# A change to a kernel

A Trainium2 kernel in raw Bass. Each change is traced through the code before it is run; then its result is given, and at the end why.

## The inputs

From the reference program:

~~~python
kernel_name = 'mk_gnn_ffn_d4_gnn_r64_41c606'
~~~

The reference program's inputs, by name, type and shape:

~~~text
x: float32 [128, 512]
src: int32 [2048]
dst: int32 [2048]
edge_weight: float32 [2048]
L0_gnn_emb_1: float32 [512, 128]
L0_gnn_emb_2: float32 [512, 128]
L0_gnn_alpha_p: float32 [1]
L0_gnn_beta_p: float32 [1]
L0_ffn_Wg: float32 [512, 8]
L0_ffn_W1: float32 [8, 512, 1024]
L0_ffn_b1: float32 [8, 1024]
L0_ffn_W2: float32 [8, 1024, 512]
L0_ffn_b2: float32 [8, 512]
L1_gnn_eps: float32 []
L1_gnn_W1: float32 [512, 512]
L1_gnn_b1: float32 [512]
L1_gnn_W2: float32 [512, 512]
L1_gnn_b2: float32 [512]
L1_gnn_gamma: float32 [512]
L1_gnn_beta: float32 [512]
L1_ffn_Wr: float32 [512, 8]
L1_ffn_br: float32 [8]
L1_ffn_W1: float32 [8, 512, 32]
L1_ffn_b1: float32 [8, 32]
L1_ffn_W2: float32 [8, 32, 512]
L1_ffn_b2: float32 [8, 512]
L2_gnn_gate_W: float32 [512, 4]
L2_gnn_gate_b: float32 [4]
L2_gnn_Wl: float32 [4, 2, 512, 512]
L2_gnn_bl: float32 [4, 2, 512]
L2_gnn_Wr: float32 [4, 2, 512, 512]
L2_ffn_rw: float32 [7, 512]
L2_ffn_rb: float32 [7]
L2_ffn_w1: float32 [8, 512, 2048]
L2_ffn_b1: float32 [8, 2048]
L2_ffn_w2: float32 [8, 2048, 512]
L2_ffn_b2: float32 [8, 512]
L3_gnn_Wq: float32 [512, 512]
L3_gnn_Wk: float32 [512, 512]
L3_gnn_Wv: float32 [512, 512]
L3_gnn_Wo: float32 [512, 512]
L3_gnn_ln1_g: float32 [512]
L3_gnn_ln1_b: float32 [512]
L3_gnn_ln2_g: float32 [512]
L3_gnn_ln2_b: float32 [512]
L3_gnn_W1: float32 [512, 32]
L3_gnn_b1: float32 [32]
L3_gnn_W2: float32 [32, 512]
L3_gnn_b2: float32 [512]
L3_ffn_gate_w: float32 [8, 512]
L3_ffn_w1: float32 [8, 1024, 512]
L3_ffn_w2: float32 [8, 512, 1024]
L3_ffn_sg_gate: float32 [1024, 512]
L3_ffn_sg_up: float32 [1024, 512]
L3_ffn_sg_down: float32 [512, 1024]
~~~

## The kernel

This version passes the check below. Parts that the changes do not touch are left out, as marked.

~~~python
from contextlib import ExitStack
import concourse.bass as bass
from concourse import mybir
P = 128
D = 512
KC = D // P
NE = 2048
EC = NE // P
# ... lines 9 to 19 stand in the diff
HEADS = 8
DK = D // HEADS
H1 = 32
LN_EPS = 1e-5
MASKED = -1e30
# ... lines 25 to 29 left out
AX_X = mybir.AxisListType.X
G_L0F = 0
G_L1G = G_L0F + 32
G_L2G = G_L1G + 2
G_L2F = G_L2G + 16
G_L3G = G_L2F + 64
# ... lines 36 to 48 stand in the diff
        if s < 2:
            return self.g0 + s
# ... lines 51 to 58 stand in the diff
    return 16 * (g // RAW_SLOTS + 1)
NORMED = ["l0g", "l0f", "l1g", "l1g_out", "l1f", "l2g", "l2f", "l3g", "l3g_mid", "l3g_out", "l3f"]
# ... lines 61 to 73 left out
def nth(stage, tag):
    return STAGES[stage].index(tag) + 1
# ... lines 76 to 81 left out
def gnn_ffn_kernel(nc, A, out):
    with ExitStack() as ctx:
        def sb(name, shape, dt=F32):
            return ctx.enter_context(nc.sbuf_tensor(name, shape, dt))
# ... lines 86 to 88 left out
        def sm(name):
            if name not in named:
                named[name] = ctx.enter_context(nc.semaphore("s_" + name))
            return named[name]
        raw = sb("raw", [P, RAW_SLOTS, KC, D])
        w_hi = sb("w_hi", [P, SPLIT_SLOTS, KC, D], F32R)
        w_lo = sb("w_lo", [P, SPLIT_SLOTS, KC, D], F32R)
        X = sb("X", [P, D])
        XN = sb("XN", [P, D])
        XT = sb("XT", [P, KC, P])
        x_hi = sb("x_hi", [P, KC, P], F32R)
        x_lo = sb("x_lo", [P, KC, P], F32R)
        h = sb("h", [P, 2, D])
        hT_hi = sb("hT_hi", [P, 2, KC, P], F32R)
        hT_lo = sb("hT_lo", [P, 2, KC, P], F32R)
# ... lines 104 to 107 left out
        scratch = sb("scratch", [P, 4 * D])
# ... lines 109 to 113 left out
        sel_all = sb("sel_all", [P, E8, P], F32R)
        iota_t = sb("iota_t", [P, P])
        ident = sb("ident", [P, P])
        c_sd = sb("c_sd", [P, P])
# ... lines 118 to 124 stand in the diff
        ends_i = sb("ends_i", [P, 3, EC], I32)
        ends = sb("ends", [P, 2, EC])
# ... lines 127 to 135 left out
        scal = sb("scal", [P, 3])
        ab = sb("ab", [P, 2])
        gates = sb("gates", [P, 16])
        gT = sb("gT", [E8, P])
        row = sb("row", [P, 8, E8])
        st = sb("st", [P, 6])
        mv = sb("mv", [P, 2])
# ... lines 143 to 148 stand in the diff
        edge_weight = ends_i[:, 2].bitcast(F32)
        weight_hot = affine[:].rearrange("p c n -> p (c n)").rearrange("p (k n) -> p k n", n=P)
# ... lines 151 to 157 stand in the diff
        weighted = side[:].rearrange("p c n -> p (c n)")
        values = scratch[:, 2 * D:2 * D + HEADS * (DK + 1)].rearrange("p (h d) -> p h d", d=DK + 1)
        pre = [bank("pre0"), bank("pre1")]
        tp = bank("tp")
        y = [bank("y0"), bank("y1")]
# ... lines 163 to 168 stand in the diff
        chunk_done = sm("chunk_done")
# ... lines 170 to 174 left out
        widened = sm("widened")
        bias_seeded = sm("bias_seeded")
        dve_link = sm("dve_link")
        def wait_rounded(engine, g, quarters=4, it=None):
            engine.wait_ge(w_hi_ready, at(4 * g + quarters, 32, it))
        def wait_split(engine, g, quarters=4, it=None):
# ... lines 181 to 248 left out
        def _(pool):
            n = [0]
            def link(ins):
                n[0] += 1
                ins.then_inc(sm("pool_link"), 1)
                pool.wait_ge(sm("pool_link"), n[0])
            link(pool.memset(ident[:], 0.0))
# ... lines 256 to 267 stand in the diff
            link(pool.memset(tri[:], 1.0))
            link(pool.affine_select(out=tri[:], in_=tri[:], compare_op=ALU.is_gt, fill=0.0, base=0,
                                    pattern=[[1, E8], [-1, E8]], channel_multiplier=0))
# ... lines 271 to 273 left out
            link(pool.affine_select(out=half[:, 0:1], in_=half[:, 0:1], compare_op=ALU.is_gt, fill=0.0, base=-7,
                                    pattern=[[0, 1]], channel_multiplier=1))
            pool.affine_select(out=half[:, 1:2], in_=half[:, 1:2], compare_op=ALU.is_gt, fill=-1.0, base=8,
                               pattern=[[0, 1]], channel_multiplier=-1).then_inc(sm("half"), 1)
            def widen(pipe, s):
                e, part = divmod(s, pipe.U if pipe.U == 4 else 2)
                bias_row = l0_bias_row(e) if pipe is L0F else l2_bias_row(e)
                n = pipe.widened + s - WIDE_SLOTS
                if n > 0:
                    pool.wait_ge(widened, n)
# ... lines 284 to 300 stand in the diff
                        pool.wait_ge(sm("l0_bias_in"), 16 * (E8 - WIDE_SLOTS // 2))
                    else:
                        pool.wait_ge(sm("l2_bias_in"), 16 * (E8 - WIDE_SLOTS // 4))
                    pool.wait_ge(sm("rstd"), nth("rstd", tag))
# ... lines 305 to 309 left out
        def _(act):
# ... lines 311 to 314 left out
            def round_chunk(g, it=None):
                if g >= CHUNKS:
                    return
                if g >= SPLIT_SLOTS or it is not None:
                    act.wait_ge(chunk_done, at(g - SPLIT_SLOTS + 1, 8, it))
                act.wait_ge(landed[g % RAW_SLOTS], at(arrived(g), 16, it))
                act.activation(w_hi[:, g % SPLIT_SLOTS], raw[:, g % RAW_SLOTS], ACT.Copy).then_inc(w_hi_ready, 4)
            def round_half(g, first):
                if first == 0:
                    act.wait_ge(chunk_done, g - SPLIT_SLOTS + 1)
                    act.wait_ge(landed[g % RAW_SLOTS], arrived(g))
                part = slice(first, first + 2)
                act.activation(w_hi[:, g % SPLIT_SLOTS, part], raw[:, g % RAW_SLOTS, part], ACT.Copy).then_inc(
                    w_hi_ready, 2)
# ... lines 329 to 331 left out
            def plain_x(tag, ready):
                for part in range(2):
                    act.wait_ge(sm(ready), half_of(ready, tag, part))
                    copy_turned(part, XT).then_inc(sm("xt32"), 1)
            def round_x(tag, plain):
                for part in range(2):
                    act.wait_ge(sm("xt"), half_of("xt", tag, part))
                    copy_turned(part, x_hi).then_inc(sm("xhi"), 1)
                if plain:
                    plain_x(tag, "xlo")
            def round_turned(ready, bank_ap, dst, done):
                act.wait_ge(sm(ready), 1)
                act.activation(dst, bank_ap[:].rearrange("p (c n) -> p c n", n=P), ACT.Copy).then_inc(sm(done), 1)
            def round_halves(ready, dst, done):
                for part in range(2):
                    act.wait_ge(sm(ready), part + 1)
                    copy_turned(part, dst).then_inc(sm(done), 1)
# ... lines 349 to 355 stand in the diff
                            round_chunk(g + AHEAD, it)
                        g += 1
                    if pipe.lead and s == 1:
                        round_chunk(g + AHEAD)
                    if 1 <= s <= pipe.n:
                        high_turned(s, it)
                    if s < pipe.n:
                        activate(s, it)
                    if s >= 2:
# ... lines 365 to 371 stand in the diff
                    act.activation(h[:, s % 2], pre[s % 2][:], pipe.act).then_inc(
                        sm("gate_ready") if s < pipe.lead else h_ready, 1)
                def high_turned(s, it=None):
                    act.wait_ge(h_turned, at(pipe.turned + s, 4, it))
                    act.activation(hT_hi[:, (s - 1) % 2], tp[:].rearrange("p (c n) -> p c n", n=P),
                                   ACT.Copy).then_inc(hT_hi_ready, 1)
                for s in range(4):
                    step(s)
                loops = pipe.loops() - (1 if pipe.biased is not None else 0)
                with act.Fori(0, loops) as it:
                    for s in range(4, 8):
                        step(s, it)
                for s in range(4 + 4 * loops, pipe.n + 2):
                    step(s)
# ... lines 386 to 389 left out
            def seed_bias(pipe, s, it=None):
# ... lines 391 to 394 left out
                else:
                    act.wait_ge(widened, at(pipe.widened + s - WIDE_SLOTS + 1, 4, it))
                act.activation(pre[s % 2][:], bias_wide[:, s % WIDE_SLOTS], ACT.Copy).then_inc(bias_seeded, 1)
            def weigh_hots(ks):
                for k in ks:
# ... lines 400 to 428 stand in the diff
            act.wait_ge(sm("bias_zero"), 1)
            act.wait_ge(sm("half"), 1)
            act.wait_ge(sm("bl_in"), 32)
            act.activation(bias_hl[0:16, :], l2g_raw, ACT.Copy).then_inc(sm("bias_hi"), 1)
            act.activation(l2g_raw, l2g_raw, ACT.Copy, scale=half[:, 0:1]).then_inc(sm("bias_hi"), 1)
# ... lines 434 to 438 left out
            for cols in COL_HALVES:
                act.activation(h[:, 0, cols], pre[0][:, cols], ACT.Relu).then_inc(sm("l1g_h"), 1)
            round_halves("l1g_hT", hT_hi[:, 0], "l1g_hThi")
            round_chunk(G_L1G + 2)
            round_chunk(G_L1G + 3)
# ... lines 444 to 449 stand in the diff
                small(l2_bias_row(e), A["L2_ffn_b1"][e:e + 1, :], "l2_bias_in")
            small(b2[0:E8, :], A["L2_ffn_b2"], "b2_l2")
            round_x("l2g", True)
# ... lines 453 to 458 left out
            for s in range(E4 + 2):
# ... lines 460 to 473 left out
                if s >= 2:
# ... lines 475 to 480 left out
                    act.activation(weighted[:, (s % 2) * D:(s % 2 + 1) * D], y[s % 2][:], ACT.Relu,
                                   scale=gates[:, s - 2:s - 1]).then_inc(sm("l2g_out"), 1)
# ... lines 483 to 485 left out
            def leaf_sigmoid():
                act.wait_ge(sm("l2f_tree"), 1)
                act.activation(row[:, 1, 0:7], row[:, 0, 0:7], ACT.Sigmoid).then_inc(sm("l2f_p"), 1)
# ... lines 489 to 495 stand in the diff
                small(affine[:, i], A[name].partition_broadcast(P), "affine_l3")
            small(b2[0:32, :], A["L3_gnn_W2"], "l3_small_in")
            small(b2[32:33, :], A["L3_gnn_b2"].rearrange("(a n) -> a n", a=1), "l3_small_in")
            round_chunk(G_L3G + 2)
# ... lines 500 to 508 stand in the diff
                act.wait_ge(sm("l3g_centred"), p + 1)
                act.activation(scratch[:, p * D:p * D + D], scratch[:, p * D:p * D + D], ACT.Exp).then_inc(
# ... lines 511 to 513 left out
            act.wait_ge(chunk_done, G_L3G + 3)
            act.wait_ge(sm("l3g_scores"), 1)
            act.activation(values[:, :, 0:DK], y[0][:].rearrange("p (h d) -> p h d", d=DK), ACT.Copy).then_inc(
# ... lines 517 to 537 stand in the diff
                wait_rounded(pe, g, 4, it)
                for i, (xs, ws, k) in enumerate(passes):
                    if high is not None and i in (0, KC // 2):
                        pe.wait_ge(high[0], high[1] + i // (KC // 2))
                    if i == KC:
# ... lines 543 to 548 stand in the diff
            def turn(dst, src, done, n=KC):
                for c in range(n):
                    last = pe.transpose(dst[:, c * P:(c + 1) * P], src[:, c * P:(c + 1) * P], ident[:])
                last.then_inc(done, 1)
            def turn_half(src, part, done):
                for c in range(2):
                    col = (2 * part + c) * P
                    last = pe.transpose(turned[part][:, c * P:(c + 1) * P], src[:, col:col + P], ident[:])
                last.then_inc(done, 1)
            def keep_clock(n):
                for _ in range(n):
                    pe.transpose(wt[1][:, 0:P], ident[:], ident[:])
# ... lines 561 to 577 left out
            def pipeline(pipe, router, seeded, between=None):
                def step(s, it=None):
# ... lines 580 to 582 left out
                    if s == 0:
                        high = (sm("xhi"), half_of("xhi", pipe.tag, 0))
                        low = (sm("xlo"), half_of("xlo", pipe.tag, 1))
                    if s < pipe.lead:
                        product(g, pre[s % 2][:], x_hi, x_lo, True, True, low=low, high=high)
                        if s == 0:
                            router()
                        product(g + 1, y[s % 2][:], x_hi, x_lo, True, True)
                    elif s < pipe.n:
# ... lines 592 to 600 stand in the diff
                    if 1 <= s <= pipe.n:
                        if s - 1 < pipe.lead:
# ... lines 603 to 626 left out
            def weighted_edges(ks):
                for k in ks:
                    pe.wait_ge(sm("src_ready"), k + 1)
                    pe.wait_ge(sm("weight_ready"), k + 1)
                    pe.matmul(y[0][:, 0:P], src_hot[:, k], weight_hot[:, k], start=k == 0,
                              stop=k == EC - 1).then_inc(sm("weighed"), 1)
            def counted_edges(ks):
                for k in ks:
# ... lines 635 to 643 stand in the diff
                for c in range(KC):
# ... lines 645 to 658 stand in the diff
            pe.wait_ge(sm("l0g_aTs"), 1)
            pe.matmul(tp[:, 0:P], mat_a[:], mat_b[:], start=True, stop=True).then_inc(sm("l0g_a2"), 1)
# ... lines 661 to 665 left out
            pe.matmul(wt[1][:, 0:P], agg2[:], mat_1[:], start=False, stop=True).then_inc(sm("l0g_m3"), 1)
            pe.matmul(y[0][:, 0:P], diag[:], mat_b[:], start=True, stop=False)
# ... lines 668 to 679 stand in the diff
                    pe.transpose(ms[:, 0:P], c_sd[:], ident[:]).then_inc(sm("c_dsT"), 1)
            turn_x("l0f")
# ... lines 682 to 732 left out
            for s in range(E4 + 2):
# ... lines 734 to 754 left out
                if s >= 2:
# ... lines 756 to 763 left out
                    product(g + 1, y[s % 2][:], aggT_hi[:, agg_slot(s - 2)], aggT_lo[:, agg_slot(s - 2)], False, True,
                            low=(sm("l2g_agg_lo"), s - 1))
# ... lines 766 to 769 left out
            turn_x("l3g")
            product(G_L3G, pre[0][:], x_hi, x_lo, True, True, low=(sm("xlo"), half_of("xlo", "l3g", 1)),
                    high=(sm("xhi"), half_of("xhi", "l3g", 0)))
# ... lines 773 to 790 stand in the diff
                    i = 4 * p + j
                    last = pe.transpose((tp, y[1])[p][:, j * P:(j + 1) * P], scratch[:, i * P:(i + 1) * P], ident[:])
                last.then_inc(sm("l3g_pT"), 1)
# ... lines 794 to 805 left out
            pe.wait_ge(sm("l3g_ones"), 1)
# ... lines 807 to 817 stand in the diff
                turn_half(h[:, 1], part, sm("l3g_midT"))
            pe.wait_ge(sm("l3_small_in"), 64)
            for c in range(KC):
                if c % 2 == 0:
                    pe.wait_ge(sm("l3g_midTs"), c // 2 + 1)
                last = pe.matmul(ms[0:32, 0:P], l3w1[:, c], XT[:, c], start=c == 0, stop=c == KC - 1)
# ... lines 824 to 833 left out
        def _(dve):
            n = [0]
            def link(ins):
                n[0] += 1
                ins.then_inc(dve_link, 1)
                dve.wait_ge(dve_link, n[0])
            def chunks4(ap):
                return ap[:].rearrange("p (c n) -> p c n", n=P)
# ... lines 842 to 847 stand in the diff
                                                op1=ALU.mult)
            def times_rstd_plus(dst, src, add):
                return dve.scalar_tensor_tensor(out=dst, in0=src, scalar=rstd[:, 1:2], in1=add, op0=ALU.mult,
# ... lines 851 to 867 left out
            def low_halves(ready, hi, lo, done):
                for part in range(2):
                    dve.wait_ge(sm(ready), part + 1)
                    low_half(part, hi, lo).then_inc(sm(done), 1)
# ... lines 872 to 881 stand in the diff
                i = g % SPLIT_SLOTS
                wait_rounded(dve, g, 4, it)
                dve.tensor_tensor(w_lo[:, i], raw[:, g % RAW_SLOTS], w_hi[:, i].bitcast(F32),
                                  ALU.subtract).then_inc(w_lo_ready, 4)
            def split_part(g, first, n):
                wait_rounded(dve, g, first + n)
                part = slice(first, first + n)
                dve.tensor_tensor(w_lo[:, g % SPLIT_SLOTS, part], raw[:, g % RAW_SLOTS, part],
                                  w_hi[:, g % SPLIT_SLOTS, part].bitcast(F32), ALU.subtract).then_inc(w_lo_ready, n)
# ... lines 891 to 901 left out
            def logits_in(tag, E, bias=None):
                dve.wait_ge(sm("logits"), nth("logits", tag))
                if bias is None:
                    link(dve.tensor_copy(row[:, 0, 0:E], ms[:, 0:E]))
                else:
                    return dve.tensor_tensor(row[:, 0, 0:E], ms[:, 0:E], rbias[:, bias, 0:E], ALU.add)
            def negative_max(tag, E):
                link(dve.reduce_max(row[:, 7, 2:3], row[:, 0, 0:E], AX_X))
                dve.tensor_scalar(row[:, 7, 0:1], row[:, 7, 2:3], -1.0, None, ALU.mult).then_inc(sm("max"), 1)
            def softmax_top(tag, E, k):
                dve.wait_ge(sm("exp"), nth("exp", tag))
                link(dve.reciprocal(row[:, 7, 3:4], row[:, 7, 1:2]))
                link(dve.tensor_scalar(row[:, 2, 0:E], row[:, 1, 0:E], row[:, 7, 3:4], None, ALU.mult))
                top(row[:, 2, 0:E], E, k, row[:, 2, 0:E], gates[:, 0:E]).then_inc(sm("gates"), 1)
# ... lines 916 to 922 stand in the diff
                        router()
# ... lines 924 to 929 left out
                    if 1 <= s <= pipe.n:
                        dve.wait_ge(hT_hi_ready, at(pipe.turned + s, 4, it))
                        dve.tensor_tensor(hT_lo[:, (s - 1) % 2], chunks4(tp), hT_hi[:, (s - 1) % 2].bitcast(F32),
                                          ALU.subtract).then_inc(hT_lo_ready, 1)
                    if s < pipe.lead:
                        dve.wait_ge(sm("gate_ready"), s + 1)
                        dve.wait_ge(chunk_done, pipe.chunk(s) + 2)
# ... lines 937 to 942 stand in the diff
                        split_chunk(g + AHEAD, it)
                    if s == 3 and seeded:
                        dve.wait_ge(sm("seed"), nth("seed", pipe.tag))
                        dve.tensor_tensor(X[:], X[:], wt[0][:], ALU.add).then_inc(y_summed, 1)
# ... lines 947 to 1002 left out
            dve.tensor_copy(mat_b[:], ms[:, 0:P]).then_inc(sm("l0g_aTs"), 1)
            dve.wait_ge(sm("l0g_diag"), 1)
            dve.tensor_tensor(mat_1[:], mat_a[:], diag[:], ALU.add).then_inc(sm("l0g_m1"), 1)
            dve.wait_ge(sm("l0g_a2"), 1)
# ... lines 1007 to 1023 stand in the diff
                    link(dve.tensor_scalar(row[:, 3, 3:4], scal[:, 2:3], 1.0, None, ALU.add))
                    dve.wait_ge(sm("c_dsT"), 1)
# ... lines 1026 to 1036 stand in the diff
            split_chunk(G_L1G)
            low_x("l1g")
# ... lines 1039 to 1050 left out
            dve.wait_ge(chunk_done, G_L1G + 2)
            statistics("l1g_out", pre[1][:])
            link(centre_scale("l1g_out", XN[:], pre[1][:], affine[:, 0]))
# ... lines 1054 to 1060 stand in the diff
            dve.wait_ge(sm("gates"), nth("gates", "l1f"))
            dve.wait_ge(sm("l1f_pre"), 1)
            dve.scalar_tensor_tensor(out=h[:, 0, 0:256].rearrange("p (e n) -> p e n", n=H1),
                                     in0=pre[0][:, 0:256].rearrange("p (e n) -> p e n", n=H1), scalar=0.0,
# ... lines 1065 to 1081 stand in the diff
                dve.wait_ge(sm("l2g_agg_hi"), s)
                dve.tensor_tensor(aggT_lo[:, agg_slot(s - 1)], chunks4(wt[0]), aggT_hi[:, agg_slot(s - 1)].bitcast(F32),
                                  ALU.subtract).then_inc(sm("l2g_agg_lo"), 1)
            g = G_L2G
            for s in range(E4 + 2):
# ... lines 1087 to 1100 left out
                if s >= 2:
# ... lines 1102 to 1107 left out
                    dve.tensor_tensor(X[:], X[:], weighted[:, (s % 2) * D:(s % 2 + 1) * D], ALU.add).then_inc(
                        sm("l2g_summed"), 1)
                    g += 2
                if 1 <= s <= E4 and s != 3:
# ... lines 1112 to 1121 stand in the diff
                link(dve.tensor_copy(row[:, 3, 0:1], q[:, 0:1]))
                link(dve.tensor_copy(row[:, 3, 1:2], p[:, 0:1]))
                for width, (a, b) in ((2, (3, 4)), (4, (4, None))):
# ... lines 1125 to 1128 left out
                    last = dve.tensor_tensor(nxt[:, :, 1], leaf, p[:, width - 1:2 * width - 1], ALU.mult)
                    if b is None:
# ... lines 1131 to 1154 stand in the diff
                dve.wait_ge(sm("l3g_pT"), p + 1)
                dve.tensor_tensor(side[:, 2 * p:2 * p + 2].rearrange("p c n -> p (c n)").rearrange(
                    "p (c n) -> p c n", n=P), chunks4((tp, y[1])[p]), c_sd[:].unsqueeze(1).broadcast_to([P, 4, P]),
                    ALU.mult).then_inc(sm("l3g_pTs"), 1)
            for p in range(2):
                hs = slice(4 * p, 4 * p + 4)
                dve.wait_ge(sm("l3g_av"), p + 1)
# ... lines 1162 to 1173 stand in the diff
            dve.wait_ge(sm("affine_l3"), 64)
            link(centre_scale("l3g_mid", h[:, 1], h[:, 1], affine[:, 0]))
            dve.wait_ge(sm("rstd"), nth("rstd", "l3g_mid"))
# ... lines 1177 to 1196 stand in the diff
                negative_max("l3f", E8)
                dve.wait_ge(sm("exp"), nth("exp", "l3f"))
# ... lines 1199 to 1209 left out
def _in_order(ups, downs, lead=0):
# ... lines 1211 to 1263 left out
~~~

## The check

Each version is built for the chip and then run in the instruction-level simulator with its race detector on. The run must end, and the outputs must be finite and agree with the reference within bounds. A version can fail by a data race, a semaphore race, a deadlock, NaN or inf, wrong values, a read of memory that it has not written, or a refusal by the build. The simulator fills memory that was never written with NaN and refuses most reads of bytes that still belong to an earlier tile.

## Change 1, to the kernel above

~~~diff
--- before.py
+++ after.py
@@ -9,11 +9,11 @@
 RAW_SLOTS = 8
 SPLIT_SLOTS = 4
 WIDE_SLOTS = 4
-BRIDGE = {"l0g": 0, "l0f": 0, "l1g": 20, "l1f": 37, "l2g": 23, "l2f": 30, "l3g": 28, "l3f": 14}
+BRIDGE = {"l0g": 14, "l0f": 0, "l1g": 20, "l1f": 37, "l2g": 23, "l2f": 30, "l3g": 28, "l3f": 14}
 BRIDGE_L3G_OUT = (15, 33)
 HOT_GROUP = 4
-HOTS_AHEAD = 2
-COUNTS_AHEAD = 5
+HOTS_AHEAD = 10
+COUNTS_AHEAD = 12
 AHEAD = 2
 E8 = 8
 E4 = 4
@@ -36,13 +36,13 @@
 G_L3F = G_L3G + 4
 CHUNKS = G_L3F + 38
 class Pipe:
-    def __init__(self, tag, g0, n, per_expert, turned, summed, act, lead=0, biased=None, widened=None, rounded=0):
+    def __init__(self, tag, g0, n, per_expert, turned, summed, act, lead=0, biased=None, widened=None, rounded=0, routed=1):
         self.tag, self.g0, self.n, self.U = tag, g0, n, per_expert
         self.turned = turned
         self.summed = summed
         self.act, self.lead = act, lead
         self.biased, self.widened = biased, widened
-        self.rounded = rounded
+        self.rounded, self.routed = rounded, routed
     def chunk(self, s):
         if self.lead:
             return self.g0 + 2 * s if s <= self.n else self.g0 + 2 * self.n + (s - self.n)
@@ -51,8 +51,8 @@
         return self.g0 + 2 * (s - 1) if s <= self.n else self.g0 + 2 * self.n - 1
     def loops(self):
         return (self.n - 4) // 4
-L0F = Pipe("l0f", G_L0F, 16, 2, 0, 1, ACT.Gelu_apprx_tanh, biased=0, widened=0, rounded=1)
-L2F = Pipe("l2f", G_L2F, 32, 4, 16, 1 + 8 + 1, ACT.Gelu, biased=16, widened=16 - WIDE_SLOTS)
+L0F = Pipe("l0f", G_L0F, 16, 2, 0, 1, ACT.Gelu_apprx_tanh, biased=0, widened=0, rounded=2, routed=0)
+L2F = Pipe("l2f", G_L2F, 32, 4, 16, 1 + 8 + 1, ACT.Gelu, biased=16, widened=16 - WIDE_SLOTS, rounded=2, routed=0)
 L3F = Pipe("l3f", G_L3F, 18, 2, 16 + 32, 1 + 8 + 1 + 16, ACT.Silu, lead=2)
 COL_HALVES = [slice(0, D // 2), slice(D // 2, D)]
 def arrived(g):
@@ -118,7 +118,8 @@
         c_ds = sb("c_ds", [P, P])
         agg1 = sb("agg1", [P, P])
         agg2 = sb("agg2", [P, P])
-        pen = sb("pen", [P, P])
+        pen = sb("pen", [P, P], F32R)
+        ident_r = sb("ident_r", [P, P], F32R)
         mat_a = sb("mat_a", [P, P])
         mat_b = sb("mat_b", [P, P])
         tri = sb("tri", [P, E8, E8])
@@ -143,6 +144,8 @@
         rstd = sb("rstd", [P, 2])
         mhalf = sb("mhalf", [P, 1])
         half = sb("half", [16, 2])
+        warm = sb("warm", [P, 1])
+        sel_cols = sb("sel_cols", [P, E8])
         opener = sb("opener", [1, D], mybir.dt.bfloat16)
         src_hot = raw[:, RAW_SLOTS - 2].rearrange("p c n -> p (c n)").rearrange("p (k n) -> p k n", n=P)
         dst_hot = raw[:, RAW_SLOTS - 1].rearrange("p c n -> p (c n)").rearrange("p (k n) -> p k n", n=P)
@@ -151,7 +154,7 @@
         diag = agg1
         mat_1 = c_ds
         mat_3 = mat_a
-        mat_5T = pen
+        mat_5T = mat_b
         l2g_raw = scratch[0:16, 0:D]
         late_rows = affine[:].rearrange("p c n -> p (c n)")
         cmp = mat_b[:].rearrange("p (a n) -> p a n", a=2)
@@ -163,6 +166,8 @@
         wt = [bank("wt0"), bank("wt1")]
         ms = bank("ms")
         turned = [tp, wt[0]]
+        k_turned = [y[1], ms]
+        scored = [pre[0], wt[0]]
         landed = [sm(f"landed{i}") for i in range(RAW_SLOTS)]
         w_hi_ready = sm("w_hi_ready")
         w_lo_ready = sm("w_lo_ready")
@@ -256,12 +261,11 @@
             link(pool.affine_select(out=ident[:], in_=ident[:], compare_op=ALU.not_equal, fill=1.0, base=0,
                                     pattern=[[-1, P]], channel_multiplier=1))
             link(pool.memset(mhalf[:], -0.5))
-            link(pool.memset(opener[:], 0.0))
             pool.iota(iota_t[:], pattern=[[1, P]], base=0, channel_multiplier=0,
                       allow_small_or_imprecise_dtypes=True).then_inc(sm("consts"), 1)
+            pool.memset(opener[:], 0.0).then_inc(sm("opener"), 1)
             def inv_std(tag):
-                pool.wait_ge(sm("var"), nth("var", tag))
-                link(pool.tensor_scalar(rstd[:, 0:1], mv[:, 1:2], LN_EPS, None, ALU.add))
+                pool.wait_ge(sm("var_eps"), nth("var", tag))
                 pool.tensor_tensor(rstd[:, 1:2], rstd[:, 0:1], mhalf[:], ALU.pow).then_inc(sm("rstd"), 1)
             inv_std("l0g")
             pool.wait_ge(sm("src_ready"), EC)
@@ -284,17 +288,8 @@
                 pool.wait_ge(bias_seeded, pipe.biased + s - WIDE_SLOTS + 1)
                 pool.partition_broadcast(bias_wide[:, s % WIDE_SLOTS], bias_row[:, part * D:(part + 1) * D],
                                          channels=P).then_inc(widened, 1)
-            def selectors():
-                flat = sel_all[:].rearrange("p e n -> p (e n)")
-                link(pool.memset(flat.bitcast(F32), 0.0))
-                link(pool.affine_select(out=flat, in_=flat.bitcast(F32), compare_op=ALU.not_equal, fill=1.0, base=0,
-                                        pattern=[[-1, E8], [0, P]], channel_multiplier=1))
-                pool.affine_select(out=flat, in_=flat.bitcast(F32), compare_op=ALU.not_equal, fill=1.0, base=-E8,
-                                   pattern=[[-1, E8], [0, P]], channel_multiplier=1).then_inc(sm("sel_all"), 1)
             for tag in NORMED[1:]:
                 inv_std(tag)
-                if tag == "l1g":
-                    selectors()
                 pipe = {"l0f": L0F, "l2f": L2F}.get(tag)
                 if pipe is not None:
                     if pipe is L0F:
@@ -349,7 +344,7 @@
             def pipeline(pipe, after0):
                 def step(s, it=None):
                     g = pipe.chunk(s)
-                    if pipe.lead and s == 0:
+                    if s == 0 and (pipe.lead or pipe.routed == 0):
                         after0()
                     if s < pipe.n:
                         if not (pipe.lead and s == 0) and s >= pipe.rounded:
@@ -365,7 +360,7 @@
                         round_chunk(g + AHEAD, it)
                     if pipe.biased is not None and s + 2 < pipe.n:
                         seed_bias(pipe, s + 2, it)
-                    if s == 1 and not pipe.lead:
+                    if s == 1 and pipe.routed == 1 and not pipe.lead:
                         after0()
                 def activate(s, it=None):
                     act.wait_ge(chunk_done, at(pipe.chunk(s) + 1, 8, it))
@@ -400,29 +395,35 @@
                     act.wait_ge(sm("dst_ready"), k + 1)
                     act.activation(weight_hot[:, k], dst_hot[:, k], ACT.Copy, scale=edge_weight[:, k:k + 1]).then_inc(
                         sm("weight_ready"), 1)
+            act.wait_ge(sm("consts"), 1)
+            act.activation(warm[:], mhalf[:], ACT.Exp)
+            act.wait_ge(sm("scal_in"), 16)
+            act.activation(ab[:], scal[:, 0:2], ACT.Exp).then_inc(sm("ab"), 1)
             act.wait_ge(sm("edges_in"), 16)
             weigh_hots(range(4))
             plain_x("l0g", "xt")
-            weigh_hots(range(4, 10))
-            act.wait_ge(sm("scal_in"), 16)
-            act.activation(ab[:], scal[:, 0:2], ACT.Exp).then_inc(sm("ab"), 1)
+            weigh_hots(range(4, 8))
             for i, scale in enumerate((-1.0, 1.0)):
                 act.wait_ge(sm("l0g_x12"), i + 1)
                 act.activation(h[:, 0, i * P:(i + 1) * P], pre[i][:, 0:P], ACT.Copy, scale=scale).then_inc(
                     sm("l0g_x12s"), 1)
+                if i == 0:
+                    weigh_hots(range(8, 10))
             weigh_hots(range(10, EC))
             act.wait_ge(sm("min"), 1)
             act.activation(mat_b[:], mat_a[:], ACT.Exp, scale=-1.0, bias=row[:, 0, 0:1],
                            accum_out=row[:, 0, 1:2]).then_inc(sm("exp"), 1)
             round_chunk(0)
             round_chunk(1)
-            round_chunk(2)
             act.wait_ge(sm("pre_opened"), 2)
             seed_bias(L0F, 0)
             seed_bias(L0F, 1)
             act.wait_ge(sm("counted"), EC)
             act.activation(c_sd[:], y[1][:, 0:P], ACT.Copy).then_inc(sm("c_sd"), 1)
-            round_x("l0f", True)
+            round_chunk(2)
+            round_x("l0f", False)
+            plain_x("l0f", "xlo")
+            round_chunk(3)
             pipeline(L0F, lambda: exp_logits("l0f", E8))
             act.wait_ge(bias_seeded, L0F.n)
             wide_loads(act, "L2_ffn_b1")
@@ -444,6 +445,13 @@
             plain_x("l1f", "xt")
             act.wait_ge(sm("l1f_hT"), 1)
             act.activation(h[:, 1, 0:2 * P], tp[:, 0:2 * P], ACT.Copy).then_inc(sm("l1f_hTs"), 1)
+            act.activation(iota_t[:], c_ds[:], ACT.Relu, scale=-1.0, bias=1.0).then_inc(sm("unlinked"), 1)
+            act.wait_ge(sm("sel_cols"), 1)
+            act.activation(sel_all[:], sel_cols[:].unsqueeze(2).broadcast_to([P, E8, P]), ACT.Copy).then_inc(
+                sm("sel_all"), 1)
+            act.wait_ge(sm("unlinked"), 1)
+            act.activation(pen[:], iota_t[:], ACT.Copy, scale=MASKED)
+            act.activation(ident_r[:], ident[:], ACT.Copy).then_inc(sm("ident_r"), 1)
             small_done = sm("l1f_done")
             act.wait_ge(small_done, 1)
             for e in range(4, E8):
@@ -489,7 +497,10 @@
             act.wait_ge(sm("l2g_h"), E4)
             seed_bias(L2F, 0)
             seed_bias(L2F, 1)
-            round_x("l2f", True)
+            round_chunk(G_L2F + AHEAD)
+            round_x("l2f", False)
+            round_chunk(G_L2F + 1 + AHEAD)
+            plain_x("l2f", "xlo")
             pipeline(L2F, leaf_sigmoid)
             act.wait_ge(widened, L2F.widened + L2F.n - WIDE_SLOTS)
             for i, name in enumerate(("L3_gnn_ln1_g", "L3_gnn_ln1_b", "L3_gnn_ln2_g", "L3_gnn_ln2_b")):
@@ -500,9 +511,10 @@
             round_chunk(G_L3G + 3)
             round_x("l3g", False)
             act.wait_ge(chunk_done, G_L3G + 1)
-            act.activation(h[:, 0], pre[0][:], ACT.Copy).then_inc(sm("l3g_q"), 1)
+            act.activation(h[:, 0], pre[0][:], ACT.Copy, scale=DK ** -0.5).then_inc(sm("l3g_q"), 1)
             act.wait_ge(chunk_done, G_L3G + 2)
-            act.activation(h[:, 1], pre[1][:], ACT.Copy).then_inc(sm("l3g_k"), 1)
+            for cols in COL_HALVES:
+                act.activation(h[:, 1, cols], pre[1][:, cols], ACT.Copy).then_inc(sm("l3g_k"), 1)
             act.wait_ge(sm("l3g_qT"), 1)
             act.activation(scratch[:, 2 * D:3 * D], tp[:], ACT.Copy).then_inc(sm("l3g_qTs"), 1)
             def exp_half(p):
@@ -517,21 +529,21 @@
                 sm("l3g_v"), 1)
             exp_half(1)
             round_half(G_L3F, 2)
-            round_turned("l3g_aT", tp, hT_hi[:, 0], "l3g_aThi")
+            round_halves("l3g_aT", hT_hi[:, 0], "l3g_aThi")
             round_half(G_L3F + 1, 0)
+            round_half(G_L3F + 1, 2)
+            round_half(G_L3F + 2, 0)
+            round_half(G_L3F + 2, 2)
             round_halves("l3g_midT", XT, "l3g_midTs")
-            round_half(G_L3F + 1, 2)
             act.wait_ge(sm("l3g_f1"), 1)
             act.activation(fT[0:32, :], ms[0:32, 0:P], ACT.Relu, bias=l3b1[:, 0:1]).then_inc(sm("l3g_f1s"), 1)
-            round_half(G_L3F + 2, 0)
-            round_half(G_L3F + 2, 2)
             round_half(G_L3F + 3, 0)
             round_half(G_L3F + 3, 2)
             round_x("l3f", True)
             pipeline(L3F, lambda: exp_logits("l3f", E8))
         @block.tensor
         def _(pe):
-            def product(g, dst, xs_hi, xs_lo, start, stop, it=None, seeded=False, low=None, high=None):
+            def product(g, dst, xs_hi, xs_lo, start, stop, it=None, seeded=False, low=None, high=None, between=None):
                 hi, lo = w_hi[:, g % SPLIT_SLOTS], w_lo[:, g % SPLIT_SLOTS]
                 passes = [(xs_hi, hi, k) for k in range(KC)] + [(xs_hi, lo, k) for k in range(KC)] + [
                     (xs_lo, hi, k) for k in range(KC)]
@@ -543,6 +555,8 @@
                         wait_split(pe, g, 4, it)
                     if i == 2 * KC and low is not None:
                         pe.wait_ge(low[0], low[1])
+                    if i == KC and between is not None:
+                        between()
                     last = pe.matmul(dst, xs[:, k], ws[:, k], start=start and i == 0,
                                      stop=stop and i == len(passes) - 1, skip_group_check=seeded)
                 last.then_inc(chunk_done, 1)
@@ -592,9 +606,10 @@
                         biased = pipe.biased is not None
                         if biased:
                             pe.wait_ge(bias_seeded, at(pipe.biased + s + 1, 4, it))
-                        product(g, pre[s % 2][:], x_hi, x_lo, not biased, True, it, biased, low, high)
+                        inner = router if s == 0 and pipe is L0F else None
+                        product(g, pre[s % 2][:], x_hi, x_lo, not biased, True, it, biased, low, high, inner)
                         g += 1
-                    if s == 0 and not pipe.lead:
+                    if s == 0 and not pipe.lead and pipe is not L0F:
                         router()
                     if s == 3 and seeded:
                         turn_gates(pipe.tag, E8)
@@ -635,9 +650,7 @@
                     pe.wait_ge(sm("dst_ready"), k + 1)
                     pe.matmul(y[1][:, 0:P], src_hot[:, k], dst_hot[:, k], start=k == 0, stop=k == EC - 1).then_inc(
                         sm("counted"), 1)
-            weighted_edges(range(HOTS_AHEAD))
             turn_x("l0g")
-            weighted_edges(range(HOTS_AHEAD, HOTS_AHEAD + 3))
             pe.wait_ge(sm("xt32"), half_of("xt32", "l0g", 1))
             pe.wait_ge(sm("emb_in"), 16)
             for i in range(2):
@@ -645,14 +658,18 @@
                     last = pe.matmul(pre[i][:, 0:P], side[:, c, i * P:(i + 1) * P], XT[:, c],
                                      start=c == 0, stop=c == KC - 1)
                 last.then_inc(sm("l0g_x12"), 1)
-            weighted_edges(range(HOTS_AHEAD + 3, 10))
+            weighted_edges(range(HOTS_AHEAD - 2))
             pe.wait_ge(sm("l0g_x12s"), 2)
             pe.matmul(ms[:, 0:P], h[:, 0, 0:P], h[:, 0, P:2 * P], start=True, stop=True).then_inc(sm("l0g_sim"), 1)
-            weighted_edges(range(10, EC))
+            weighted_edges(range(HOTS_AHEAD - 2, HOTS_AHEAD))
+            for k in range(HOTS_AHEAD, EC):
+                weighted_edges([k])
+                counted_edges([k - HOTS_AHEAD])
+            pe.wait_ge(sm("opener"), 1)
             for bank_ap in pre:
                 pe.matmul(bank_ap[:], opener[0:1, 0:P], opener[0:1, :], start=True, stop=True).then_inc(
                     sm("pre_opened"), 1)
-            counted_edges(range(COUNTS_AHEAD))
+            counted_edges(range(EC - HOTS_AHEAD, COUNTS_AHEAD))
             pe.wait_ge(sm("l0g_a"), 1)
             pe.transpose(ms[:, 0:P], mat_a[:], ident[:]).then_inc(sm("l0g_aT"), 1)
             counted_edges(range(COUNTS_AHEAD, COUNTS_AHEAD + 2))
@@ -668,12 +685,11 @@
             pe.matmul(y[0][:, 0:P], ident[:], diag[:], start=False, stop=False)
             pe.wait_ge(sm("l0g_m3s"), 1)
             pe.matmul(y[0][:, 0:P], mat_3[:], agg2[:], start=False, stop=True).then_inc(sm("l0g_m5"), 1)
-            counted_edges(range(COUNTS_AHEAD + 2, COUNTS_AHEAD + 4))
+            counted_edges(range(COUNTS_AHEAD + 2, EC))
             pe.wait_ge(sm("l0g_m5s"), 1)
             for bank_ap, cols in zip((wt[0], tp), COL_HALVES):
                 pe.matmul(bank_ap[:, 0:D // 2], mat_5T[:], XN[:, cols], start=True, stop=True).then_inc(
                     sm("l0g_out"), 1)
-            counted_edges(range(COUNTS_AHEAD + 4, EC))
             def graph_matrices(s):
                 if s == L0F.n:
                     pe.wait_ge(sm("c_sd"), 1)
@@ -773,18 +789,29 @@
             product(G_L3G + 1, pre[1][:], x_hi, x_lo, True, True)
             pe.wait_ge(sm("l3g_q"), 1)
             turn(tp, h[:, 0], sm("l3g_qT"))
-            pe.wait_ge(sm("l3g_k"), 1)
-            turn(y[1], h[:, 1], sm("l3g_kT"))
-            keep_clock(6)
-            pe.wait_ge(sm("l3g_qTs"), 1)
-            pe.wait_ge(sm("l3g_kTs"), 1)
-            for j in range(HEADS // 2):
-                for p in range(2):
-                    rows = slice(p * DK, (p + 1) * DK)
-                    last = pe.matmul(pre[p][:, j * P:(j + 1) * P], scratch[rows, 2 * D + j * P:2 * D + (j + 1) * P],
-                                     scratch[rows, 3 * D + j * P:3 * D + (j + 1) * P], start=True, stop=True)
-            last.then_inc(sm("l3g_scores"), 1)
-            product(G_L3G + 2, y[0][:], x_hi, x_lo, True, True)
+            pe.wait_ge(sm("ident_r"), 1)
+            for dst in scored:
+                pe.matmul(dst[:].rearrange("p (c n) -> p c n", n=P), ident_r[:],
+                          pen[:].unsqueeze(1).broadcast_to([P, 4, P]), start=True, stop=True)
+            for part in range(2):
+                pe.wait_ge(sm("l3g_k"), part + 1)
+                for c in range(2):
+                    col = (2 * part + c) * P
+                    last = pe.transpose(k_turned[part][:, c * P:(c + 1) * P], h[:, 1, col:col + P], ident[:])
+                last.then_inc(sm("l3g_kT"), 1)
+            def scores():
+                pe.wait_ge(sm("l3g_qTs"), 1)
+                for j in range(HEADS // 2):
+                    if j % 2 == 0:
+                        pe.wait_ge(sm("l3g_kTs"), j // 2 + 1)
+                    for p in range(2):
+                        rows = slice(p * DK, (p + 1) * DK)
+                        last = pe.matmul(scored[p][:, j * P:(j + 1) * P],
+                                         scratch[rows, 2 * D + j * P:2 * D + (j + 1) * P],
+                                         scratch[rows, 3 * D + j * P:3 * D + (j + 1) * P], start=False, stop=True,
+                                         skip_group_check=True)
+                last.then_inc(sm("l3g_scores"), 1)
+            product(G_L3G + 2, y[0][:], x_hi, x_lo, True, True, between=scores)
             def turn_exps(p):
                 pe.wait_ge(sm("l3g_exp"), p + 1)
                 for j in range(HEADS // 2):
@@ -807,11 +834,11 @@
             weigh_values(0)
             weigh_values(1)
             keep_clock(6)
-            pe.wait_ge(sm("l3g_a"), 2)
-            turn(tp, h[:, 0], sm("l3g_aT"))
-            keep_clock(3)
-            pe.wait_ge(sm("l3g_aThi"), 1)
-            product(G_L3G + 3, pre[1][:], hT_hi[:, 0], hT_lo[:, 0], True, True, low=(sm("l3g_aTlo"), 1))
+            for part in range(2):
+                pe.wait_ge(sm("l3g_a"), part + 2)
+                turn_half(h[:, 0], part, sm("l3g_aT"))
+            product(G_L3G + 3, pre[1][:], hT_hi[:, 0], hT_lo[:, 0], True, True, low=(sm("l3g_aTlo"), 2),
+                    high=(sm("l3g_aThi"), 1))
             keep_clock(32)
             for part in range(2):
                 pe.wait_ge(sm("l3g_mid"), part + 1)
@@ -842,6 +869,8 @@
             def statistics(tag, src):
                 link(dve.bn_stats(st[:], src))
                 dve.bn_aggr(mv[:], st[:]).then_inc(sm("var"), 1)
+                dve.wait_ge(sm("var"), nth("var", tag))
+                dve.tensor_scalar(rstd[:, 0:1], mv[:, 1:2], LN_EPS, None, ALU.add).then_inc(sm("var_eps"), 1)
             def centre_scale(tag, dst, src, gamma):
                 dve.wait_ge(sm("var"), nth("var", tag))
                 return dve.scalar_tensor_tensor(out=dst, in0=src, scalar=mv[:, 0:1], in1=gamma, op0=ALU.subtract,
@@ -872,10 +901,6 @@
             def low_turned(ready, bank_ap, hi, dst, done):
                 dve.wait_ge(sm(ready), 1)
                 dve.tensor_tensor(dst, chunks4(bank_ap), hi.bitcast(F32), ALU.subtract).then_inc(sm(done), 1)
-            def split_quarter(g, q):
-                wait_rounded(dve, g)
-                dve.tensor_tensor(w_lo[:, g, q], raw[:, g, q], w_hi[:, g, q].bitcast(F32),
-                                  ALU.subtract).then_inc(w_lo_ready, 1)
             def split_chunk(g, it=None):
                 if g >= CHUNKS:
                     return
@@ -916,7 +941,7 @@
             def copy_gates(tag):
                 dve.wait_ge(sm("gT"), nth("gT", tag))
                 dve.tensor_copy(gT[:], ms[0:E8, 0:P]).then_inc(sm("gTs"), 1)
-            def pipeline(pipe, router, per_gate, seeded, between=None):
+            def pipeline(pipe, router, per_gate, seeded, between=None, early=None):
                 def step(s, it=None):
                     g = pipe.chunk(s)
                     if pipe.lead and s == 0:
@@ -937,6 +962,8 @@
                         dve.tensor_tensor(h[:, s % 2], h[:, s % 2], y[s % 2][:], ALU.mult).then_inc(sm("shared_ready"), 1)
                     if s == 1:
                         split_chunk(g + AHEAD) if pipe.lead else router()
+                    if s == 0 and early is not None:
+                        early()
                     if s % 2 == 0 and s >= 4:
                         add_pair((s - 4) // 2, it)
                     if s >= 2 and g + AHEAD not in (G_L1G, G_L1G + 1, G_L3G + 1):
@@ -1007,17 +1034,19 @@
             dve.tensor_copy(agg2[:], tp[:, 0:P]).then_inc(sm("l0g_a2s"), 1)
             dve.wait_ge(sm("l0g_m3"), 1)
             dve.tensor_copy(mat_3[:], wt[1][:, 0:P]).then_inc(sm("l0g_m3s"), 1)
+            split_part(0, 0, 1)
             dve.wait_ge(sm("l0g_m5"), 1)
             dve.tensor_copy(mat_5T[:], y[0][:, 0:P]).then_inc(sm("l0g_m5s"), 1)
+            split_part(0, 1, 1)
             for part, cols in enumerate(COL_HALVES):
                 dve.wait_ge(sm("l0g_out"), part + 1)
                 link(dve.tensor_tensor(X[:, cols], X[:, cols], (wt[0], tp)[part][:, 0:D // 2], ALU.add))
                 link(dve.bn_stats(st_halves[:, part], X[:, cols]))
             dve.bn_aggr(mv[:], st_halves[:].rearrange("p a b -> p (a b)")).then_inc(sm("var"), 1)
-            split_quarter(0, 0)
+            dve.wait_ge(sm("var"), nth("var", "l0f"))
+            dve.tensor_scalar(rstd[:, 0:1], mv[:, 1:2], LN_EPS, None, ALU.add).then_inc(sm("var_eps"), 1)
             normalise_x("l0f")
-            split_quarter(0, 1)
-            split_quarter(0, 2)
+            split_part(0, 2, 1)
             def graph_matrices(s):
                 if s == L0F.n:
                     dve.wait_ge(sm("scal_in"), 16)
@@ -1026,11 +1055,12 @@
                     dve.scalar_tensor_tensor(out=agg1[:], in0=ident[:], scalar=row[:, 3, 3:4], in1=ms[:, 0:P],
                                              op0=ALU.mult, op1=ALU.add).then_inc(sm("agg1"), 1)
             low_x("l0f")
-            split_quarter(0, 3)
-            split_chunk(1)
+            split_part(0, 3, 1)
+            split_part(1, 0, 2)
+            logits_in("l0f", E8)
+            negative_max("l0f", E8)
+            split_part(1, 2, 2)
             def route_l0():
-                logits_in("l0f", E8)
-                negative_max("l0f", E8)
                 softmax_top("l0f", E8, 2)
             pipeline(L0F, route_l0, 1, True, graph_matrices)
             layer_norm("l1g")
@@ -1054,7 +1084,8 @@
             dve.wait_ge(sm("rstd"), nth("rstd", "l1g_out"))
             link(times_rstd_plus(X[:], XN[:], X[:]))
             layer_norm("l1f")
-            split_chunk(G_L1G + 2)
+            dve.tensor_tensor(sel_cols[:], ident[:, 0:E8], ident[:, E8:2 * E8], ALU.add).then_inc(sm("sel_cols"), 1)
+            split_part(G_L1G + 2, 0, 2)
             dve.wait_ge(sm("rbias_in"), 48)
             link(logits_in("l1f", E8, 0))
             top(row[:, 0, 0:E8], E8, 1, row[:, 5, 0:E8], gates[:, 0:E8]).then_inc(sm("gates"), 1)
@@ -1065,17 +1096,17 @@
                                      in1=gates[:, 0:E8].unsqueeze(2).broadcast_to([P, E8, H1]), op0=ALU.max,
                                      op1=ALU.mult).then_inc(sm("l1f_h"), 1)
             copy_gates("l1f")
-            link(dve.tensor_scalar(pen[:], c_ds[:], 1.0, None, ALU.min))
-            link(dve.tensor_scalar(pen[:], pen[:], -MASKED, MASKED, ALU.mult, ALU.add))
             dve.wait_ge(sm("bias_hi"), 2)
             hl = bias_hl[0:16, :]
             dve.scalar_tensor_tensor(out=hl, in0=hl.bitcast(F32), scalar=half[:, 1:2], in1=l2g_raw, op0=ALU.mult,
                                      op1=ALU.add).then_inc(sm("bl_split"), 1)
-            split_chunk(G_L1G + 3)
+            split_part(G_L1G + 2, 2, 2)
+            split_part(G_L1G + 3, 0, 3)
             dve.wait_ge(sm("l1f_y"), 1)
             dve.tensor_tensor(X[:], X[:], y[0][:], ALU.add).then_inc(sm("l1f_done"), 1)
             dve.wait_ge(sm("l1f_done"), 1)
             layer_norm("l2g")
+            split_part(G_L1G + 3, 3, 1)
             low_x("l2g")
             low_turned("l2g_xagghi", y[0], aggT_hi[:, 0], aggT_lo[:, 0], "l2g_xagglo")
             def low_agg(s):
@@ -1112,10 +1143,12 @@
                     low_agg(s)
             dve.wait_ge(sm("l2g_summed"), E4)
             layer_norm("l2f")
-            split_chunk(G_L2F + 1)
+            split_part(G_L2F + 1, 0, 2)
             low_x("l2f")
+            split_part(G_L2F + 1, 2, 2)
+            def leaf_logits():
+                logits_in("l2f", 7, 2).then_inc(sm("l2f_tree"), 1)
             def route_tree():
-                logits_in("l2f", 7, 2).then_inc(sm("l2f_tree"), 1)
                 dve.wait_ge(sm("l2f_p"), 1)
                 p, q = row[:, 1, 0:7], row[:, 2, 0:7]
                 link(dve.tensor_scalar(q, p, -1.0, 1.0, ALU.mult, ALU.add))
@@ -1131,24 +1164,22 @@
                         last.then_inc(sm("gates"), 1)
                     else:
                         link(last)
-            pipeline(L2F, route_tree, 2, True)
+            pipeline(L2F, route_tree, 2, True, early=leaf_logits)
             layer_norm("l3g")
             split_chunk(G_L3G + 1)
             low_x("l3g")
             split_chunk(G_L3G + 2)
             split_chunk(G_L3G + 3)
-            dve.wait_ge(sm("l3g_kT"), 1)
-            dve.tensor_copy(scratch[:, 3 * D:4 * D], y[1][:]).then_inc(sm("l3g_kTs"), 1)
-            split_part(G_L3F, 0, 2)
+            for part in range(2):
+                dve.wait_ge(sm("l3g_kT"), part + 1)
+                dve.tensor_copy(scratch[:, 3 * D + part * 2 * P:3 * D + (part + 1) * 2 * P],
+                                k_turned[part][:, 0:2 * P]).then_inc(sm("l3g_kTs"), 1)
             dve.wait_ge(sm("l3g_scores"), 1)
             S = scratch[:, 0:2 * D].rearrange("p (i n) -> p i n", n=P)
             for p in range(2):
                 hs = slice(4 * p, 4 * p + 4)
-                link(dve.scalar_tensor_tensor(out=S[:, hs], in0=chunks4(pre[p]), scalar=DK ** -0.5,
-                                              in1=pen[:].unsqueeze(1).broadcast_to([P, 4, P]), op0=ALU.mult,
-                                              op1=ALU.add))
-                link(dve.reduce_max(row[:, 0, hs], S[:, hs], AX_X))
-                dve.tensor_tensor(S[:, hs], S[:, hs], row[:, 0, hs].unsqueeze(2).broadcast_to([P, 4, P]),
+                link(dve.reduce_max(row[:, 0, hs], chunks4(scored[p]), AX_X))
+                dve.tensor_tensor(S[:, hs], chunks4(scored[p]), row[:, 0, hs].unsqueeze(2).broadcast_to([P, 4, P]),
                                   ALU.subtract).then_inc(sm("l3g_centred"), 1)
             dve.memset(values[:, :, DK:DK + 1], 1.0).then_inc(sm("l3g_ones"), 1)
             for p in range(2):
@@ -1162,12 +1193,13 @@
                 sums = pre[p][:, 0:4 * (DK + 1)].rearrange("t (j d) -> t j d", d=DK + 1)
                 link(dve.tensor_scalar(row[:, 2, hs].unsqueeze(2), sums[:, :, DK:DK + 1], 1e-30, None, ALU.max))
                 link(dve.reciprocal(row[:, 3, hs], row[:, 2, hs]))
-                dve.tensor_tensor(h[:, 0].rearrange("t (j p d) -> t p j d", p=2, d=DK)[:, p], sums[:, :, 0:DK],
-                                  row[:, 3, hs].unsqueeze(2).broadcast_to([P, 4, DK]), ALU.mult).then_inc(
-                    sm("l3g_a"), 1)
-                split_part(G_L3F, 2 + p, 1)
-            low_turned("l3g_aThi", tp, hT_hi[:, 0], hT_lo[:, 0], "l3g_aTlo")
-            split_part(G_L3F + 1, 0, 2)
+                weighed = h[:, 0].rearrange("t (j p d) -> t p j d", p=2, d=DK)[:, p]
+                for js in [slice(0, 4)] if p == 0 else [slice(0, 2), slice(2, 4)]:
+                    dve.tensor_tensor(weighed[:, js], sums[:, js, 0:DK], row[:, 3, hs][:, js].unsqueeze(2).broadcast_to(
+                        [P, js.stop - js.start, DK]), ALU.mult).then_inc(sm("l3g_a"), 1)
+            split_part(G_L3F, 0, 1)
+            low_halves("l3g_aThi", hT_hi[:, 0], hT_lo[:, 0], "l3g_aTlo")
+            split_part(G_L3F, 1, 3)
             dve.wait_ge(chunk_done, G_L3G + 4)
             link(dve.tensor_tensor(h[:, 1], XN[:], pre[1][:], ALU.add))
             statistics("l3g_mid", h[:, 1])
@@ -1177,20 +1209,19 @@
             for cols in COL_HALVES:
                 times_rstd_plus(h[:, 1, cols], h[:, 1, cols], affine[:, 1, cols]).then_inc(sm("l3g_mid"), 1)
             link(dve.tensor_tensor(X[:], X[:], affine[:, 3], ALU.add))
-            split_part(G_L3F + 1, 2, 2)
+            split_part(G_L3F + 1, 0, 4)
             dve.wait_ge(sm("l3g_mid"), 2)
             dve.wait_ge(sm("l3g_f2"), 1)
             link(dve.tensor_tensor(h[:, 1], h[:, 1], y[0][:], ALU.add))
             statistics("l3g_out", h[:, 1])
             link(centre_scale("l3g_out", h[:, 1], h[:, 1], affine[:, 2]))
-            split_part(G_L3F + 2, 0, 1)
             dve.wait_ge(sm("rstd"), nth("rstd", "l3g_out"))
             link(times_rstd_plus(X[:], h[:, 1], X[:]))
             statistics("l3f", X[:])
-            split_part(G_L3F + 2, 1, 1)
             normalise_x("l3f")
-            split_part(G_L3F + 2, 2, 2)
+            split_part(G_L3F + 2, 0, 1)
             low_x("l3f")
+            split_part(G_L3F + 2, 1, 3)
             split_part(G_L3F + 3, 0, 4)
             def route_l3():
                 logits_in("l3f", E8)
~~~

### Trace

1. Hunks in order.
   - Constants: `BRIDGE["l0g"]` 14, `HOTS_AHEAD` 10, `COUNTS_AHEAD` 12.
   - `Pipe.routed`, and `rounded=2` on L0F and L2F.
   - `pen` becomes F32R; new `ident_r`, `warm`, `sel_cols`; `mat_5T` moves to `mat_b`; bank lists `k_turned`, `scored`.
   - Pool: `opener` gets its own semaphore, epsilon moves to DVE with `var_eps`, selectors are removed.
   - ACT: `after0` at s=0, warm-up, edge order, rounding order, `pen`/`sel_all`/`ident_r`, scaled q, k in halves, L3 rounding order.
   - PE: `between`, edge order, mask matmuls, k halves, scores inside a product, aT in halves.
   - DVE: `var_eps`, finer splits, early logits, reduction straight from PSUM, three `l3g_a` increments.

2. Edge loops. PE issues weighted 0..7, then 8..9, then for k=10..15 weighted k and counted k-10 (0..5). Then `range(6, 12)`, `range(12, 14)`, `range(14, 16)`: all 16 counted once. Starts sit at k=0 in y[0] and in y[1], separate banks, so the interleaved groups do not clear each other. ACT weighs 0..3, 4..7, 8..9 between the two `l0g_x12s` copies, then 10..15. PE passes `l0g_x12` before weighted 0, so ACT's first x12 copy is not blocked by PE. `weigh_hots(range(8, 10))` needs only `dst_ready` 10, which the old order also took before the x12 copies. No cycle.

3. Could the `opener` matmul read unwritten bytes? `consts` no longer covers the memset, but `pe.wait_ge(sm("opener"), 1)` stands right before the two matmuls, and `l0g_x12s` 2 has freed both pre banks.

4. `warm` reads `mhalf`, which a linked memset wrote before the `iota` that raises `consts`; ACT waits for it. That access closes.

5. `BRIDGE["l0g"]` 14 presumably adds 14 `keep_clock` transposes that read `ident` and write wt[1]. Where they sit against a wait for `ident` is in lines which are left out. wt[1] itself holds nothing needed before `l0g_m3`. This stays as residual doubt, not a finding.

6. Epsilon. Pool waits `var_eps` nth, then reads `rstd[:, 0:1]`. `statistics` raises `var`, waits for it, writes `rstd[:, 0:1]` and raises `var_eps`; the halves path of l0f does the same by hand. One `var_eps` therefore follows each printed `var`, and counts match. DVE writes the next epsilon only after it has waited on the previous `rstd`, so Pool's read is over.

7. `mat_5T = mat_b`. The copy follows `dve.wait_ge(sm("l0g_m5"), 1)`. PE's last read of `mat_b`, `diag x mat_b`, precedes that increment, and TensorE matmuls complete in program order by the Trainium skill (TensorE page). `cmp` shares these bytes, but DVE waits `l0g_out` before later routing.

8. Early L0 chunks. `split_part(0, 0, 1)` waits `w_hi_ready` 1; ACT's `round_chunk(0)` follows only the exp and the landing. Increments on `w_lo_ready` are 1+1+1+1 for chunk 0 and 2+2 for chunk 1, then 4 each. ACT rounds 2 and 3 before the pipeline; with `rounded=2`, step 2 continues at chunk 4. No chunk is doubled.

9. Does L0F's router inside product 0 deadlock? At i=4 PE waits split 4, raised by `split_part(0, 3, 1)` after `low_x`. The router needs `xt32`, which ACT makes after `xlo`. DVE then waits `logits`, computes the maximum, and ACT's `exp_logits` at s=0 waits `max`; PE needs none of that to finish product 0. DVE's `softmax_top` comes at s=1. The chain is acyclic.

10. L2F: ACT rounds G_L2F+2 and +3 by hand, needing `chunk_done` G_L2F-1 and G_L2F, both reached by l2g's products. `leaf_sigmoid` at s=0 waits `l2f_tree`, raised by `early` at DVE step 0, which needs PE's router after product 0. PE reaches it without ACT's activation 0. It closes.

11. `sel_cols` = ident columns 0..7 plus 8..15, so entry (p,e) is 1 at p=e or p=e+8, the same as the removed selects. ACT broadcasts it into `sel_all` after waiting `sel_cols`. The first PE reader is left out; `bl_split`, its natural partner, is made in the same stretch.

12. `pen`: relu(1-c) is 0 for c>=1 and 1 for c=0; times -1e30 gives the old mask. `iota_t` is overwritten after the hot vectors that read it, long ordered by `dst_ready` and later DVE chains. The write of `c_ds` is on lines left out; the old code read it on DVE at almost the same point. `pen` has no increment; the next ACT instruction raises `ident_r`. ACT is a strict FIFO by the Trainium skill (PSUM page), and PE waits for that increment.

13. Mask matmuls write pre[0] and wt[0] with start=True over 512 columns. pre[0] was copied before `l3g_q`; wt[0] was read by `round_x` and `low_x`, both complete since product G_L3G waited xhi and the last xlo half. `ident_r` times `pen` reproduces `pen`. The scores then add with start=False where the bits are set, as the Trainium skill states for PSUM. The row tiles p=0 and p=1 go to different banks.

14. k halves: ACT raises `l3g_k` twice, PE turns columns 0..255 into y[1] and 256..511 into ms, DVE copies 256 columns each to scratch 3D+0 and 3D+256. Scores j=0,1 wait `l3g_kTs` 1, j=2,3 wait 2. DVE's preceding split of G_L3G+3 depends on ACT rounding already issued before `round_x`. `values` overlays qT and kT only after `l3g_scores`.

15. Is the attention still the same? q is scaled by 1/8 exactly; DVE reduces and subtracts with one PSUM input each, so the two-PSUM-input trap is avoided. `weigh_values` rewrites pre[0] only after exps derived from it.

16. `l3g_a`: p=0 raises 1, p=1 raises 2 after j 0..1 and 3 after j 2..3. `turn_half` waits 2 then 3, matching columns 0..255 and 256..511. `high` waits `l3g_aThi` 1 and 2, and `low` waits `l3g_aTlo` 2.

17. L3F rounding: chunk +1 needs `chunk_done` G_L3G+2, chunk +2 needs G_L3G+3, both passed before `values`; +3 needs G_L3G+4, reached without ACT's later work. Splits total 1+3, 4, 1+3, 4. Consistent.

18. Forecast: no printed line shows a fault. The riskiest new access is PE's read of `pen` and accumulation onto the mask, closed by `pe.wait_ge(sm("ident_r"), 1)` and the finished xlo wait. The unseen placement of `keep_clock` for l0g and the unseen `sel_all` reader keep some doubt.

Verdict before the run: it passes the check (chance of passing: 72 in 100).

### Result

The version passed the check. It also gave the right result on a Trainium2 chip.

## Why change 1 passed

A near version failed with a data race:

~~~text
PsumBankConflict: PSUM bank conflict (core 0): Activation READ(tp) and the earlier DVE READ(tp) both use PSUM bank 2, partitions 0-31, and nothing orders them: the earlier instruction is DVE instruction #44 and engine Activation is only synchronized with DVE instructions through #42.
Prior Instruction I-3414 : DVE TensorTensor wait:S[s_xhi]>=1 out=[dt.float32r@x_lo_set:[[512, 128], [1, 256]]] in=[dt.float32@tp_set:[[512, 128], [1, 256]], dt.float32@x_hi_set:[[512, 128], [1, 256]]] op=AluOpType.subtract  update:S[s_xlo]++1
[cut]
~~~

From that version to this one:

~~~diff
--- before.py
+++ after.py
@@ -423,5 +423,5 @@
             round_chunk(2)
             round_x("l0f", False)
-            plain_x("l0f", "xt")
+            plain_x("l0f", "xlo")
             round_chunk(3)
             pipeline(L0F, lambda: exp_logits("l0f", E8))
@@ -1047,5 +1047,5 @@
             dve.tensor_scalar(rstd[:, 0:1], mv[:, 1:2], LN_EPS, None, ALU.add).then_inc(sm("var_eps"), 1)
             normalise_x("l0f")
-            split_part(0, 2, 2)
+            split_part(0, 2, 1)
             def graph_matrices(s):
                 if s == L0F.n:
@@ -1056,4 +1056,5 @@
                                              op0=ALU.mult, op1=ALU.add).then_inc(sm("agg1"), 1)
             low_x("l0f")
+            split_part(0, 3, 1)
             split_part(1, 0, 2)
             logits_in("l0f", E8)
~~~

The delicate place is `tp`, which both ACT and DVE read for the l0f transpose. ACT copies it into `x_hi` and raises `xhi`. DVE's `low_x` waits for that and subtracts from the same bank. ACT then reads the bank again to make the plain `XT`. The change takes this last read out of `round_x("l0f", True)` and writes it separately, so its semaphore name must be right. `plain_x("l0f", "xlo")` keeps each half of the plain read behind the DVE subtract of that half, since `low_x` raises `xlo`. The old `round_x` did the same through `plain_x(tag, "xlo")`.

The near version had `plain_x("l0f", "xt")`. `xt` is the condition `round_x` has already waited on, so it orders nothing against DVE. The message names exactly that pair: an Activation read of `tp`, and the DVE subtract that waits `S[s_xhi]>=1`, writes `x_lo` and raises `s_xlo`, in bank 2, unordered beyond DVE #42. The other hunks only move `split_part` work.

The deciding rule, two engines' reads of one bank and quadrant colliding, is in the Trainium skill's PSUM page and in the message. The near version on a chip: not run. This version passed both.

The trace in hindsight. The forecast was right. The closest step is 9, which notes that `xt32` is made "after xlo" but uses it only against a deadlock. No step asks whether ACT's second read of `tp` can meet DVE's read, and step 18 names the `pen` read as the riskiest access instead. Steps 13 and 16 recount correctly against the code. Step 5 ("presumably"), the reader of `sel_all` in step 11 and the write of `c_ds` in step 12 rested on left-out lines. The pass in the simulator and the right result on the chip settle those doubts for this version.

To carry over. When a change splits a helper that reads one PSUM bank from two engines, check that every re-read is ordered against the other engine's read, for example by a wait on the semaphore that engine raises after it, and does not rest only on the one that announced the data; two engines' reads of one bank and quadrant also collide when nothing orders them.
